# A change to a kernel

A Trainium2 kernel in raw Bass. Each change is traced through the code before it is run; then its result is given, and at the end why.

## The inputs

From the reference program:

~~~python
kernel_name = 'mk_gnn_resnorm_d4_gnn_r32_0ce99b'
~~~

The reference program's inputs, by name, type and shape:

~~~text
x: float32 [3125, 128]
src: int32 [50000]
dst: int32 [50000]
edge_attr_128: float32 [50000, 128]
edge_attr_4: float32 [50000, 4]
edge_attr_8: float32 [50000, 8]
edge_type_32: int32 [50000]
node_type_16: int32 [3125]
L0_gnn_Wk: float32 [2, 16, 128, 128]
L0_gnn_Wq: float32 [2, 16, 128, 128]
L0_gnn_Wv: float32 [2, 16, 128, 128]
L0_gnn_Wa: float32 [2, 16, 128, 128]
L0_gnn_Watt: float32 [2, 8, 32, 16, 16]
L0_gnn_Wmsg: float32 [2, 8, 32, 16, 16]
L0_gnn_pri: float32 [2, 8, 32]
L0_gnn_skip: float32 [2, 16]
L0_gnn_ln_g: float32 [2, 128]
L0_gnn_ln_b: float32 [2, 128]
L0_gnn_ff_w: float32 [128, 128]
L0_gnn_ff_b: float32 [128]
L1_gnn_We: float32 [128, 128]
L1_gnn_be: float32 [128]
L1_gnn_W1: float32 [256, 128]
L1_gnn_b1: float32 [128]
L1_gnn_W2: float32 [128, 128]
L1_gnn_b2: float32 [128]
L2_gnn_W_up_s: float32 [32, 32]
L2_gnn_W_up_v: float32 [32, 32]
L2_gnn_A1: float32 [8, 64]
L2_gnn_b1: float32 [64]
L2_gnn_A2: float32 [64, 64]
L2_gnn_b2: float32 [64]
L2_gnn_A3: float32 [64, 128]
L2_gnn_W_out_s: float32 [64, 32]
L2_gnn_W_out_v: float32 [64, 32]
L3_gnn_W1: float32 [128, 128]
L3_gnn_b1: float32 [128]
L3_gnn_g1: float32 [128]
L3_gnn_bt1: float32 [128]
L3_gnn_W2: float32 [128, 128]
L3_gnn_b2: float32 [128]
L3_gnn_g2: float32 [128]
L3_gnn_bt2: float32 [128]
~~~

## The kernel

This version passes the check below. Parts that the changes do not touch are left out, as marked.

~~~python
# ... lines 1 to 7 stand in the diff
P = 128
N, E = 3125, 50000
NT = -(-N // P)
NP = NT * P
W = 512
# ... lines 13 to 16 left out
NC = NP // CH
TILES = EP // P
STREAMS, BLOCK, SEEK = 56, 8, 8
TURNS, BLOCKS = TILES // STREAMS, STREAMS // BLOCK
EARLY_TURNS = 13
SEEKS = (range(13, 30), range(30, TILES // SEEK))
COUNTS = {"qkv0": range(0, 24), "tab0": range(24, 152), "att0": range(152, 176), "upd0": range(176, 196),
          "qkv1": range(196, 220), "tab1": range(220, 348), "att1": range(348, 372), "upd1": range(372, TILES)}
EXT = N + 1
# ... lines 26 to 31 stand in the diff
PIECES = 16
FIRST_WIPES = 12
EARLY_WIPES = 21
# ... lines 35 to 38 left out
CHUNK = 4
# ... lines 40 to 45 left out
    def sb(self, name, shape, dt=F32):
        return self.stack.enter_context(self.nc.sbuf_tensor(f"{self.tag}_{name}", shape, dt))
    def ps(self, name, shape=(P, W)):
        return self.stack.enter_context(self.nc.psum_tensor(f"{self.tag}_{name}", list(shape), F32))
    def sem(self, name):
        s = self.nc.alloc_semaphore(f"{self.tag}_{name}")
        self.sems.append(s)
        return s
# ... lines 54 to 77 left out
def at(q, k, d):
    return q + (k + d) // 4, (k + d) % 4
def linked(eng, sem):
    return linked_from(eng, sem, 0)
def linked_from(eng, sem, begins):
    done = [begins]
    def link(ins):
        done[0] += 1
        ins.then_inc(sem, 1)
        eng.wait_ge(sem, done[0])
    return link
def constants(nc, K):
    with Stage(nc, "cst") as s:
# ... lines 91 to 93 left out
        head, tile, part = s.sb("head", [P, P], I32), s.sb("tile", [P, HS], I32), s.sb("part", [P, 1], I32)
        headf, tilef = s.sb("headf", [P, P]), s.sb("tilef", [P, HS])
        low, high = s.sb("low", [P, 1], I32), s.sb("high", [P, 1], I32)
# ... lines 97 to 99 left out
        def _(pool):
# ... lines 101 to 115 left out
            link(nc.gpsimd.iota(part[:, :], pattern=[[0, 1]], base=0, channel_multiplier=1))
# ... lines 117 to 120 left out
        def _(dve):
            dve.wait_ge(made, 15)
            done = [15]
            def link(ins):
# ... lines 125 to 130 stand in the diff
            link(nc.vector.tensor_scalar(high[:, :], part[:, :], 3, None, ALU.arith_shift_right))
            link(nc.vector.tensor_copy(lowf[:, :], low[:, :]))
            link(nc.vector.tensor_copy(highf[:, :], high[:, :]))
# ... lines 134 to 137 left out
def prepare(nc, K, D, hx, w):
    C = EP // P
    with Stage(nc, "idx") as s:
        searchable, typed, loaded, tiles_in, fetched, wiper, formed, opened, made = (
            s.sem(x) for x in ("searchable", "typed", "loaded", "tiles_in", "fetched", "wiper", "formed", "opened", "made"))
        marked, ranked, counted, celled, degreed, sought = (
            s.sem(x) for x in ("marked", "ranked", "counted", "celled", "degreed", "sought"))
# ... lines 145 to 147 left out
        based, placed_rows, kinded, alphaed, gated, numbered, blank, sent, filled, rows_in = (
            s.sem(x) for x in ("based", "placed_rows", "kinded", "alphaed", "gated", "numbered", "blank", "sent", "filled", "rows_in"))
# ... lines 150 to 153 left out
        bias = s.sb("bias", [P, C], BF16)
# ... lines 155 to 184 left out
        bank, shift, place, base, kind, alpha = (s.ps(x) for x in ("bank", "shift", "place", "base", "kind", "alpha"))
        S = search_space(s)
# ... lines 187 to 190 left out
        def _(sp):
            sp.wait_ge(wiper, 1)
            for i in range(2):
                part = slice(i * SLOTS // 2, (i + 1) * SLOTS // 2)
                sp.dma_start(slots_d[:, part, :], K.zero[:, 0:SLOTS // 2 * ROW].rearrange("p (t d) -> p t d", d=ROW)).then_inc(blank, 16)
# ... lines 196 to 200 left out
        def _(act):
# ... lines 202 to 218 left out
            act.dma_start(D.start_bias.rearrange("(p c) -> p c", p=P), bias[:, :]).then_inc(marks_out, 16)
# ... lines 220 to 223 left out
            nc.scalar.activation(K.rank_own[:, :, :].rearrange("p j g -> p (j g)"), bank[:, 0:TILES], ACT.Copy).then_inc(kept, 1)
# ... lines 225 to 227 left out
            for l in range(LAYERS):
                nc.scalar.activation(gates[:, l, :], gate[:, l:l + 1].broadcast_to([NTYPES, P]), ACT.Copy).then_inc(gated, 1)
            load_projection(nc, K, D, act, 0, w)
            act.wait_ge(degreed, 1)
            with nc.allow_non_contiguous_dma(reason="one number of each node"):
                act.dma_start(D.degree.rearrange("(t p) -> p t", p=P), K.degree[:, :]).then_inc(stored, 16)
# ... lines 234 to 238 left out
        def _(pool):
            nc.gpsimd.iota(node_i[:, :], pattern=[[P, NT]], base=0, channel_multiplier=1).then_inc(fetched, 1)
            nc.gpsimd.memset(K.zero[:, :], 0.0).then_inc(wiper, 1)
            nc.gpsimd.iota(ids[:, :], pattern=[[1, SLOTS]], base=0, channel_multiplier=0).then_inc(numbered, 1)
# ... lines 243 to 267 left out
        def _(pe):
# ... lines 269 to 286 left out
            pe.wait_ge(counted, 1)
# ... lines 288 to 293 left out
        def _(dve):
# ... lines 295 to 328 left out
            dve.wait_ge(numbered, 2)
# ... lines 330 to 364 left out
            dve.sem_inc(counted, 1)
# ... lines 366 to 384 left out
            for i in range(EARLY_TURNS):
                search(nc, K, dve, S, i, i)
            dve.wait_ge(filled, 16)
# ... lines 388 to 399 stand in the diff
        sp.dma_start(rows[:, i * WIPE:(i + 1) * WIPE], K.zero[:, 0:WIPE]).then_inc(K.cleared, 16)
def load_chunks(nc, K, D, sp):
    short, whole = (G - (CHUNKS - 1) * CHUNK) * J * HEADS, (CHUNKS - 1) * CHUNK * W
# ... lines 403 to 407 left out
def search_space(s):
    S = Names()
    S.sought, S.weighed, S.counted, S.placed = (s.sem(x) for x in ("s_sought", "s_weighed", "s_counted", "s_placed"))
    S.seek = [s.ps(f"seek{u}") for u in range(2)]
    S.equal = [s.sb(f"equal{u}", [P, P]) for u in range(2)]
    S.found, S.again, S.away = (s.sb(x, [P, SEEK]) for x in ("found", "again", "away"))
    return S
def lay_cells(nc, K, pe, S, i, turn):
    half = SEEK // 2
    for h in range(2):
        if i >= 1:
            pe.wait_ge(S.weighed, (2 * (i - 1) + h + 1) * half)
        for j in range(half):
            col = turn * SEEK + h * half + j
            last = nc.tensor.transpose(S.seek[h][:, j * P:(j + 1) * P], K.cell[:, col:col + 1].broadcast_to([P, P]), K.ident[:, :])
        last.then_inc(S.sought, 1)
def search(nc, K, dve, S, i, turn):
    half = SEEK // 2
    for k in range(SEEK):
        col = turn * SEEK + k
        if k % half == 0:
            dve.wait_ge(S.sought, 2 * i + k // half + 1)
        if k == 0 and i >= 1:
            dve.wait_ge(S.counted, 5 * i)
        if i * SEEK + k >= 2:
            dve.wait_ge(S.weighed, i * SEEK + k - 1)
        nc.vector.scalar_tensor_tensor(S.equal[k % 2][:, :], S.seek[k // half][:, k % half * P:(k % half + 1) * P],
                                       K.cell[:, col:col + 1], K.before[:, :], ALU.is_equal, ALU.mult,
# ... lines 436 to 442 stand in the diff
    nc.vector.tensor_tensor(S.away[:, :], K.spare[:, turn * SEEK % STREAMS:turn * SEEK % STREAMS + SEEK], K.cell[:, part], ALU.subtract).then_inc(S.counted, 1)
    dve.wait_ge(S.counted, 5 * i + 3)
    nc.vector.tensor_tensor(S.away[:, :], S.away[:, :], S.again[:, :], ALU.mult).then_inc(S.counted, 1)
    dve.wait_ge(S.counted, 5 * i + 4)
    nc.vector.tensor_tensor(S.away[:, :], S.away[:, :], K.cell[:, part], ALU.add).then_inc(S.counted, 1)
    dve.wait_ge(S.counted, 5 * i + 5)
    nc.vector.tensor_copy(K.place[:, part], S.away[:, :]).then_inc(S.placed, 1)
# ... lines 450 to 455 left out
def project(nc, K, D, l, hx, w, wk, wv, rows, outs, seeks, turns):
    M = 3 * P
    n, tiles, RO = SLOTS // J, -(-NT // J), 4
    with Stage(nc, f"qkv{l}") as s:
# ... lines 460 to 466 left out
        acc = [s.ps(f"acc{j}") for j in range(J)]
# ... lines 468 to 470 left out
        S = search_space(s)
# ... lines 472 to 492 left out
        def _(pool):
            nc.gpsimd.memset(wk[:, :, :], 0.0).then_inc(w_zeroed, 1)
            nc.gpsimd.memset(wv[:, :, :], 0.0).then_inc(w_zeroed, 1)
            if l == 0:
                pool.wait_ge(K.wiped, 16 * (3 * NT - 1))
# ... lines 498 to 540 left out
        def _(act):
            def turn_out(k):
# ... lines 543 to 545 left out
                nc.scalar.activation(turn[k % 2][:, :], flip[k % 2][:, :], ACT.Copy).then_inc(copied, 1)
# ... lines 547 to 572 left out
def update(nc, K, D, l, hx, store, next_w, turns):
# ... lines 574 to 576 left out
    with Stage(nc, f"upd{l}") as s:
# ... lines 578 to 580 left out
        less, mixed, counted, summed, rooted, over, shifted, normed, graded, stored = (
# ... lines 582 to 595 left out
        acc = [s.ps(f"acc{u}") for u in range(2)]
        STACK, R, FEATS = P // 16, 2, 4
# ... lines 598 to 614 left out
        def part(k):
# ... lines 616 to 701 left out
        def _(act):
# ... lines 703 to 727 left out
            def root(r):
                act.wait_ge(summed, HALF * (r + 1))
                nc.scalar.activation(sd[:, half(r)], mv[:, half(r), 1:2].rearrange("p j o -> p (j o)"), ACT.Sqrt,
                                     bias=K.eps[:, 0:1]).then_inc(rooted, 1)
# ... lines 732 to 824 left out
def first_rows(nc, K, D, tag, x, out):
    with Stage(nc, tag) as s:
# ... lines 827 to 830 left out
        h_turned, h_copied, mapped, added, counted, summed, rooted, over, normed = (
# ... lines 832 to 845 left out
        acc, res = ([s.ps(f"{x}{u}") for u in range(2)] for x in ("acc", "res"))
# ... lines 847 to 874 left out
        def _(pe):
# ... lines 876 to 896 left out
            def join(k):
# ... lines 898 to 910 left out
                for j in range(m):
                    at = slice(j * P, (j + 1) * P)
# ... lines 913 to 927 left out
        def _(act):
# ... lines 929 to 938 left out
            for k in range(n):
# ... lines 940 to 953 left out
                nc.scalar.activation(sd[u][:, 0:m], mv[u][:, 0:m, 1:2].rearrange("p j o -> p (j o)"), ACT.Sqrt,
                                     bias=K.eps[:, 0:1]).then_inc(rooted, 1)
# ... lines 956 to 1011 left out
def next_rows(nc, K, D, tag, x, cols=None, weight=None, through=None, rows=None, scale=None, dram=None, final=None):
    with Stage(nc, tag) as s:
        n = -(-NT // J)
        sums_in = [s.sem(f"sums_in{k}") for k in range(n)]
        loaded, mapped, split, held, added, counted, summed, rooted, over, normed = (
# ... lines 1017 to 1029 left out
        acc, res = ([s.ps(f"{x}{u}") for u in range(2)] for x in ("acc", "res"))
# ... lines 1031 to 1103 left out
        def _(act):
            def copy_x(k):
# ... lines 1106 to 1109 left out
                nc.scalar.activation(x_turn[u][:, 0:size], x_flip[u][:, 0:size], ACT.Copy).then_inc(x_copied, 1)
            for k in range(n + 1):
                if k >= 1 and through is not None:
                    copy_x(k - 1)
                if k < n:
# ... lines 1115 to 1118 left out
                    nc.scalar.activation(sd[u][:, 0:m], mv[u][:, 0:m, 1:2].rearrange("p j o -> p (j o)"), ACT.Sqrt,
                                         bias=K.eps[:, 0:1]).then_inc(rooted, 1)
# ... lines 1121 to 1126 left out
        def _(dve):
# ... lines 1128 to 1148 left out
            for k in range(n):
# ... lines 1150 to 1164 left out
                last.then_inc(counted, 1)
                dve.wait_ge(counted, k + 1)
# ... lines 1167 to 1174 left out
                nc.vector.reciprocal(rs[u][:, 0:m], sd[u][:, 0:m]).then_inc(over, 1)
# ... lines 1176 to 1178 left out
                if k >= 1 and through is not None:
                    keep(k - 1)
            if through is not None:
                keep(n - 1)
def adjacency(nc, K, D, tag, rows, out, spare, low_part, relu_bias=None, prepare=None, residual=None, residual_bias=None):
    R = 4
    with Stage(nc, tag) as s:
# ... lines 1186 to 1192 stand in the diff
        span_high, span_low, marks = s.sb("span_high", [STREAMS, P], F32R), s.sb("span_low", [STREAMS, P], F32R), s.sb("marks", [STREAMS, N + N % 2], F32R)
        topped, halved, spanned = s.sem("topped"), s.sem("halved"), s.sem("spanned")
        col = s.sb("col", [P, 1])
        n = -(-N // W)
        acc = [s.ps(f"acc{c}") for c in range(n)]
        ext = s.ps("ext")
        zeroed, weights_in, made = s.sem("zeroed"), s.sem("weights_in"), s.sem("made")
        up, *down = prepare or (None,)
        tmp = [s.sb(f"tmp{i}", [P, 32]) for i in range(2)]
        bias_in, biased, root_made, scale_made, scale_out = (
            s.sem(x) for x in ("bias_in", "biased", "root_made", "scale_made", "scale_out"))
        next_bias = s.sb("next_bias", [P, P])
        root = s.sb("root", [P, NT])
        out_scale = 1.0 / (10.0 * (2 * 32) ** 0.5)
        matrix = D.matrix[0:NP * AW, :].rearrange("(t p c) o -> t p (c o)", p=P, c=AW)
        block = s.block()
        def part(c):
            return slice(c * W, min(N, c * W + W))
# ... lines 1211 to 1224 stand in the diff
                if i == R - 1 and residual is not None:
                    sp.dma_start(next_bias[:, :], residual_bias.partition_broadcast(P)).then_inc(bias_in, 16)
                if i == R and prepare is not None:
                    sp.wait_ge(scale_made, 1)
                    with nc.allow_non_contiguous_dma(reason="one number of each node"):
                        sp.dma_start(D.scale.rearrange("(t p) -> p t", p=P), K.isd_rows[:, :]).then_inc(scale_out, 16)
                if i == R - 1 and prepare is not None:
# ... lines 1232 to 1240 left out
            if prepare is not None:
                sp.wait_ge(scale_out, 16)
        @block.gpsimd
        def _(pool):
            nc.gpsimd.iota(ids, pattern=[[1, N + N % 2]], base=0, channel_multiplier=0).then_inc(numbered, 1)
            nc.gpsimd.memset(out[:, N:NP], 0.0).then_inc(padded, 1)
            pool.wait_ge(padded, 1)
            if prepare is not None:
                for m in (up, *down, *tmp):
                    nc.gpsimd.memset(m[:, :], 0.0).then_inc(zeroed, 1)
        @block.tensor
# ... lines 1252 to 1264 stand in the diff
                    last.then_inc(ended, 1)
                for own in (high, low):
                    for c in range(n):
                        if i == NT - 1 and own is low and c == 0:
                            pe.wait_ge(taken, 1)
                            nc.tensor.transpose(ext[0:STREAMS, P:2 * P], ends[:, :], K.ident[:, :]).then_inc(tipped, 1)
                        last = add(i, c, own)
                last.then_inc(used, 1)
            pe.wait_ge(copied, 1)
            pe.wait_ge(hot, 1)
            for c in range(n):
                m = even(c).stop - even(c).start
                nc.tensor.matmul(acc[c][:, 0:m], span_high[:, :], marks[:, even(c)], start=False, stop=False)
# ... lines 1278 to 1295 stand in the diff
                link(nc.vector.tensor_scalar(down[0][0:32, 0:32], tmp[0][0:32, :], out_scale, None, ALU.mult))
                for i in range(3):
                    blk = slice(32 + 32 * i, 64 + 32 * i)
# ... lines 1299 to 1304 stand in the diff
            nc.vector.tensor_copy(span_high[:, :], ext[0:STREAMS, P:2 * P]).then_inc(spanned, 1)
            dve.wait_ge(spanned, 1)
            nc.vector.tensor_tensor(span_low[:, :], ext[0:STREAMS, P:2 * P], span_high[:, :].bitcast(F32), ALU.subtract).then_inc(copied, 1)
            if relu_bias is None:
                for c in range(n):
                    dve.wait_ge(summed, c + 1)
                    nc.vector.tensor_tensor(out[:, part(c)], acc[c][:, 0:part(c).stop - part(c).start], K.isd[:, part(c)],
                                            ALU.mult).then_inc(done, 1)
# ... lines 1313 to 1322 stand in the diff
                    nc.scalar.activation(out[:, part(c)], acc[c][:, 0:part(c).stop - part(c).start], ACT.Relu,
                                         bias=col[:, 0:1]).then_inc(done, 1)
def count_tiles(nc, K, D, pool, tiles, added):
    for n, col in enumerate(tiles):
# ... lines 1327 to 1329 left out
        nc.gpsimd.indirect_dma_start(D.matrix, bass.IndirectOffsetOnAxis(ap=K.place[:, col:col + 1], axis=0),
                                     K.count[:, col:col + 1], None, compute_op=ALU.add).then_inc(added[b % BLOCKS], 16)
# ... lines 1332 to 1334 left out
def relation_table(nc, K, D, tag, wk, wv, key, value, query, turns, mark_chunks):
    Q = 4
    with Stage(nc, tag) as s:
# ... lines 1338 to 1341 left out
        part = [s.sb(f"part{q}", [P, RELS // Q, 2 * P]) for q in range(Q)]
# ... lines 1343 to 1368 left out
        def _(sp):
            sp.dma_start(D.query_nodes.rearrange("(t p) d -> p t d", p=P), query[:, :, 0:P]).then_inc(query_out, 16)
            def tile(t):
                for q in range(Q):
                    sp.wait_ge(evac_low, t * 8 + 2 * q + 2)
                    sp.wait_ge(evac_high, t * 8 + 2 * q + 2)
                    sp.dma_start(table[bass.ds(t, 1), :, q * 8:q * 8 + 8, :].rearrange("t p r d -> (t p) r d"),
                                 part[q][:, :, :]).then_inc(stored[q], 16)
# ... lines 1377 to 1403 left out
        def _(act):
            def load(t, u):
                if not (isinstance(t, int) and t < 2):
                    act.wait_ge(product, (t - 1) * 16)
                nc.scalar.activation(kv[u][:, 0, :], key[:, bass.ds(t * P, P)], ACT.Copy).then_inc(node_in, 1)
                nc.scalar.activation(kv[u][:, 1, :], value[:, bass.ds(t * P, P)], ACT.Copy).then_inc(node_in, 1)
            def tile(t, u):
                for c in range(8):
# ... lines 1412 to 1416 left out
                    nc.scalar.activation(quad_columns(c // 2, 2 + c % 2),
                                         bank[c // 2 % 2 * 4 + 2 + c % 2][:, :].rearrange("p (n r d) -> p n r d", n=2, d=QUAD),
                                         ACT.Copy).then_inc(evac_high, 1)
# ... lines 1420 to 1436 left out
def attention(nc, K, D, tag, l, spare, turns):
# ... lines 1438 to 1440 left out
    with Stage(nc, tag) as s:
# ... lines 1442 to 1455 left out
        bias, same = K.chunk_bias, K.chunk_same
# ... lines 1457 to 1484 left out
        decay, share, own, past, peer, mine, less_own = (x[:, 0:TILES] for x in hall[3:10])
# ... lines 1486 to 1611 left out
        def _(act):
# ... lines 1613 to 1626 left out
            def weigh(h):
# ... lines 1628 to 1631 left out
                at = h % CHUNK * J * HEADS
# ... lines 1633 to 1685 left out
        def _(dve):
# ... lines 1687 to 1692 left out
            def score(g):
# ... lines 1694 to 1703 left out
                at = g % CHUNK * J * HEADS
                nc.vector.tensor_reduce(logit[c % 2][:, at:at + J * HEADS], prod[g % 2][:, :, :].rearrange("p j (n d) -> p (j n) d", d=HS),
                                        AX.X, ALU.add).then_inc(reduced, 1)
            def find_top(c):
                n, u = width(c), c % 2
                at = slice(c * P, (c + 1) * P)
# ... lines 1710 to 1713 left out
                nc.vector.tensor_tensor_scan(rise[0:n, :], bias[0:n, at], pt[u][0:n, 0:P], -BIG, ALU.add, ALU.max).then_inc(rising, 1)
# ... lines 1715 to 1717 left out
                nc.vector.tensor_tensor_scan(top[u][0:n, ::-1], bias[0:n, after][:, ::-1], rise[0:n, ::-1], -BIG, ALU.add, ALU.max).then_inc(topped, 1)
# ... lines 1719 to 1722 left out
            def count_up(c):
                n, u = width(c), c % 2
                at = slice(c * P, (c + 1) * P)
# ... lines 1726 to 1729 left out
                nc.vector.tensor_tensor_scan(tally[u][0:n, 1, :], same[0:n, at], weight[u][0:n, :], 0.0, ALU.mult, ALU.add).then_inc(tallied, 1)
# ... lines 1731 to 1739 left out
            def share_out(h):
# ... lines 1741 to 1744 left out
                at = h % CHUNK * J * HEADS
# ... lines 1746 to 1791 left out
            for i, (here, run) in enumerate(((first_sum, run_sum), (first_den, run_den))):
                nc.vector.tensor_tensor(here, here, own, ALU.mult).then_inc(opened, 1)
# ... lines 1794 to 1807 left out
def graph_layers(nc, K, D, tag, x, first, sums, normal, low_part, diagonal):
    R = 4
    with Stage(nc, tag) as s:
        cells_in = [s.sem(f"cells_in{r}") for r in range(R)]
        used, ended, taken, tipped, copied, summed, evened, counted, pooled, rooted, coined = (
# ... lines 1813 to 1819 stand in the diff
        lows = [low_part[:, :].rearrange("p (t d) -> p t d", d=P), s.sb("low1", [P, NT, P], F32R)]
        span_high, span_low, marks = s.sb("span_high", [STREAMS, P], F32R), s.sb("span_low", [STREAMS, P], F32R), s.sb("marks", [STREAMS, N + N % 2], F32R)
        topped, halved, spanned = s.sem("topped"), s.sem("halved"), s.sem("spanned")
        ends = s.sb("ends", [P, STREAMS])
        n, steps = -(-N // W), -(-NT // J)
# ... lines 1825 to 1830 left out
        acc = [s.ps(f"acc{c}") for c in range(n)]
        ext = s.ps("ext")
        matrix = D.matrix[0:NP * AW, :].rearrange("(t p c) o -> t p (c o)", p=P, c=AW)
        block = s.block()
        def part(c):
            return slice(c * W, min(N, c * W + W))
        def whole(c):
# ... lines 1838 to 1844 stand in the diff
            return acc[n - 2 + k % 2]
        @block.sync
        def _(sp):
            for l in range(2):
                for i, v in enumerate(D.l3[l][1:]):
                    sp.dma_start(cols[:, l, i:i + 1], v.rearrange("(p o) -> p o", o=1)).then_inc(cols_in, 16)
# ... lines 1851 to 1857 stand in the diff
                        sp.dma_start(next_shift[:, :], D.l3[1][3].partition_broadcast(P)).then_inc(shift_in, 16)
        @block.gpsimd
        def _(pool):
            nc.gpsimd.iota(ids, pattern=[[1, N + N % 2]], base=0, channel_multiplier=0).then_inc(numbered, 1)
            nc.gpsimd.memset(sums[:, N:NP], 0.0).then_inc(padded, 1)
            pool.wait_ge(padded, 1)
        @block.tensor
        def _(pe):
            def add(l, i, own, c):
                m = even(c).stop - even(c).start
                if l and i == 0 and own is highs[l]:
# ... lines 1869 to 1884 stand in the diff
                        last.then_inc(ended, 1)
                    for own in (highs[l], lows[l]):
                        for c in range(n):
                            if i == NT - 1 and own is lows[l] and c == 0:
                                pe.wait_ge(taken, l + 1)
                                nc.tensor.transpose(ext[0:STREAMS, P:2 * P], ends[:, :], K.ident[:, :]).then_inc(tipped, 1)
                            last = add(l, i, own, c)
                    last.then_inc(used, 1)
                pe.wait_ge(copied, l + 1)
                pe.wait_ge(hot, 1)
                for c in range(n):
                    m = even(c).stop - even(c).start
                    nc.tensor.matmul(acc[c][:, 0:m], span_high[:, :], marks[:, even(c)], start=False, stop=False)
                    nc.tensor.matmul(acc[c][:, 0:m], span_low[:, :], marks[:, even(c)], start=False, stop=True).then_inc(summed, 1)
                if l == 0:
                    pe.wait_ge(weight_in, 16)
                    pe.wait_ge(evened, n)
                    for k in range(steps):
# ... lines 1903 to 1907 left out
                                                    weight[:, :], start=True, stop=True)
                        last.then_inc(mapped, 1)
        @block.scalar
# ... lines 1911 to 1918 stand in the diff
                act.wait_ge(padded, 1)
                for c in range(n):
                    if l == 0:
                        nc.scalar.activation(normal[:, whole(c)], sums[:, whole(c)], ACT.Relu,
                                             scale=gain[:, 0:1], bias=off[:, 0:1]).then_inc(lit, 1)
                        if c >= 2:
                            act.wait_ge(kept, c - 1)
                            nc.scalar.activation(highs[1][:, tiles(c - 2), :], second[:, tiles(c - 2), :], ACT.Copy).then_inc(topped, 1)
                    elif c % 2 == 0:
                        nc.scalar.activation(normal[:, whole(c)], sums[:, whole(c)], ACT.Identity, bias=off[:, 1:2]).then_inc(lit, 1)
                if l == 0:
                    for k in range(steps - 2, steps):
                        act.wait_ge(kept, k + 1)
# ... lines 1932 to 1949 stand in the diff
                nc.vector.tensor_copy(span_high[:, :], ext[0:STREAMS, P:2 * P]).then_inc(spanned, 1)
                dve.wait_ge(spanned, l + 1)
                nc.vector.tensor_tensor(span_low[:, :], ext[0:STREAMS, P:2 * P], span_high[:, :].bitcast(F32), ALU.subtract).then_inc(copied, 1)
                for c in range(n):
                    m = part(c).stop - part(c).start
                    dve.wait_ge(summed, l * n + c + 1)
                    nc.vector.tensor_tensor(sums[:, part(c)], acc[c][:, 0:m], K.isd[:, part(c)], ALU.mult).then_inc(evened, 1)
                    if c >= 1:
                        dve.wait_ge(evened, l * n + c)
                        nc.vector.bn_stats(stat[:, l, c - 1, :], sums[:, part(c - 1)]).then_inc(counted, 1)
                dve.wait_ge(evened, l * n + n)
                nc.vector.bn_stats(stat[:, l, n - 1, :], sums[:, part(n - 1)]).then_inc(counted, 1)
# ... lines 1962 to 1967 stand in the diff
                dve.wait_ge(rooted, l + 1)
                link(nc.vector.reciprocal(rs[:, l:l + 1], sd[:, l:l + 1]))
                link(nc.vector.tensor_tensor(gain[:, l:l + 1], rs[:, l:l + 1], scale, ALU.mult))
                if l == 0:
                    link(nc.vector.scalar_tensor_tensor(off[:, 0:1], off[:, 0:1], gain[:, 0:1], shift, ALU.mult, ALU.add))
                    for k in range(steps):
                        dve.wait_ge(mapped, k + 1)
                        m = tiles(k).stop - tiles(k).start
                        nc.vector.tensor_tensor(second[:, tiles(k), :], bank(k)[:, 0:m * P].rearrange("p (t d) -> p t d", d=P),
                                                K.isd_rows[:, tiles(k)].unsqueeze(2).broadcast_to([P, m, P]), ALU.mult).then_inc(kept, 1)
                        if k >= 1:
                            halve(1, k - 1, second)
                    halve(1, steps - 1, second)
# ... lines 1981 to 1984 left out
def messages(nc, K, D, tag, down):
    RR, RS, RO = 8, 8, 6
    with Stage(nc, tag) as s:
# ... lines 1988 to 2083 left out
        def _(act):
# ... lines 2085 to 2091 left out
            def copy_up(g):
                for n in range(2):
# ... lines 2094 to 2096 left out
                    nc.scalar.activation(un[g % 2][n][:, :], pu[n][:, :], ACT.Copy).then_inc(upcopied, 1)
            def copy_out(g):
# ... lines 2099 to 2102 left out
                nc.scalar.activation(out[k][:, :, :].rearrange("p j d -> p (j d)"), pback[:, :], ACT.Copy).then_inc(copied, 1)
# ... lines 2104 to 2169 left out
def build(nc, D, out):
    def dram(name, shape, dt=F32):
        return nc.dram_tensor(name, shape, dt).ap()
    D.same = dram("same", (EP,), U8)
    D.start_bias = dram("start_bias", (EP,), BF16)
    D.rank = dram("rank", (EP,), U8)
    D.query_nodes = dram("query_nodes", (NP, P))
# ... lines 2177 to 2183 stand in the diff
    D.rows = dram("rows", (NP, P))
    D.slots = dram("slots", (SLOTS * P, ROW))
    D.qkv = dram("qkv", (SLOTS * P, 3 * P))
    D.h_slots = dram("h_slots", (SLOTS * P, P))
    D.hidden = dram("hidden", (P, EP // 2))
    K = Names()
    with ExitStack() as stack:
        def sb(name, shape, dt=F32, st=stack):
            return st.enter_context(nc.sbuf_tensor(name, shape, dt))
        K.ident, K.mean, K.spread = (sb(x, [P, P]) for x in ("ident", "meanm", "spread"))
        K.mask16 = sb("mask16", [P, HS])
        K.eps, K.ones, K.pid = sb("eps", [P, 1]), sb("ones", [P, 1]), sb("pid", [P, 1])
        K.end, K.start = sb("end", [P, NT], I32), sb("start", [P, NT], I32)
# ... lines 2197 to 2203 stand in the diff
        wide = sb("a", [P, NP])
        a = wide[:, 0:NP]
        with ExitStack() as inner:
            hx = sb("hx", [P, SLOTS, ROW], st=inner)
            K.end_slot = sb("end_slot", [P, SLOTS], I32, st=inner)
            K.kvrow, K.first_node, K.first_end = sb("kvrow", [P, TILES], I32, st=inner), sb("first_node", [G, J], I32, st=inner), sb("first_end", [G, J], I32, st=inner)
            K.rank_own, K.link, K.cont = sb("rank_own", [P, J, G], st=inner), sb("link", [P, TILES], st=inner), sb("cont", [P, TILES], st=inner)
            K.chunk_bias, K.chunk_same = (sb(x, [P, CHUNKS * P + 1], BF16, st=inner) for x in ("chunk_bias", "chunk_same"))
            K.kinds, K.alpha = sb("kinds", [P, SLOTS // J], I32, st=inner), sb("alpha", [P, LAYERS, SLOTS], st=inner)
            K.cleared, K.wiped, K.chunked = (nc.alloc_semaphore(x) for x in ("cleared", "wiped", "chunked"))
            K.zero = wide
# ... lines 2215 to 2230 left out
            nc.clear_and_free_semaphores([K.cleared, K.wiped, K.chunked])
# ... lines 2232 to 2245 left out
        K.isd, diagonal = sb("isd", [P, NP]), sb("diagonal", [P, P])
# ... lines 2247 to 2286 left out
    D = Names()
    for name, a in arrays.items():
        ap = nc.dram_tensor(f"in_{name}", a.shape, mybir.dt.from_np(a.dtype), kind="ExternalInput").ap()
        D.__dict__[name] = ap
    D.l3 = [(D.L3_gnn_W1, D.L3_gnn_b1, D.L3_gnn_g1, D.L3_gnn_bt1), (D.L3_gnn_W2, D.L3_gnn_b2, D.L3_gnn_g2, D.L3_gnn_bt2)]
# ... lines 2292 to 2295 left out
~~~

## The check

Each version is built for the chip and then run in the instruction-level simulator with its race detector on. The run must end, and the outputs must be finite and agree with the reference within bounds. A version can fail by a data race, a semaphore race, a deadlock, NaN or inf, wrong values, a read of memory that it has not written, or a refusal by the build. The simulator fills memory that was never written with NaN and refuses most reads of bytes that still belong to an earlier tile.

## Change 1, to the kernel above

~~~diff
--- before.py
+++ after.py
@@ -1,7 +1,8 @@
 from contextlib import ExitStack
 import concourse.bass as bass
 import concourse.mybir as mybir
-F32, I32, BF16, U8, F32R = mybir.dt.float32, mybir.dt.int32, mybir.dt.bfloat16, mybir.dt.uint8, mybir.dt.float32r
+F32, I32, BF16, F16, U8, F32R = (
+    mybir.dt.float32, mybir.dt.int32, mybir.dt.bfloat16, mybir.dt.float16, mybir.dt.uint8, mybir.dt.float32r)
 ALU = mybir.AluOpType
 ACT = mybir.ActivationFunctionType
 AX = mybir.AxisListType
@@ -26,6 +27,7 @@
 AW = -(-(EXT + STREAMS) // 32) * 32
 NTYPES, RELS, HEADS, HS, LAYERS = 16, 32, 8, 16, 2
 SLOTS = 40
+CUT = 1536
 BIG = 1.0e30
 FAR = 1.0e6
 QUAD = 2 * HS
@@ -125,6 +127,7 @@
                 done[0] += 1
                 ins.then_inc(made, 1)
                 dve.wait_ge(made, done[0])
+            link(nc.vector.tensor_copy(K.ident16[:, :], K.ident[:, :]))
             link(nc.vector.tensor_copy(K.pid[:, :], pid[:, :]))
             link(nc.vector.tensor_copy(K.spare[:, :], spare[:, :]))
             link(nc.vector.tensor_scalar(low[:, :], part[:, :], HEADS - 1, None, ALU.bitwise_and))
@@ -388,12 +391,13 @@
             link(nc.vector.tensor_copy(K.end_slot[:, :], hx[:, :, P:P + 1].rearrange("p t o -> p (t o)")))
 def wipe_matrix(nc, K, D, sp, rows):
     cells = D.matrix[0:NP * AW, :].rearrange("(k p c) o -> k p (c o)", p=P, c=AW)
+    blank = K.zero[:, :].bitcast(F16)
     for i in rows:
         own = slice(i * P, min(N, i * P + P))
         if i:
-            sp.dma_start(cells[i][:, 0:own.start], K.zero[:, 0:own.start]).then_inc(K.wiped, 16)
-        sp.dma_start(cells[i][:, own], K.ident[:, 0:own.stop - own.start]).then_inc(K.wiped, 16)
-        sp.dma_start(cells[i][:, own.stop:AW], K.zero[:, own.stop:AW]).then_inc(K.wiped, 16)
+            sp.dma_start(cells[i][:, 0:own.start], blank[:, 0:own.start]).then_inc(K.wiped, 16)
+        sp.dma_start(cells[i][:, own], K.ident16[:, 0:own.stop - own.start]).then_inc(K.wiped, 16)
+        sp.dma_start(cells[i][:, own.stop:AW], blank[:, own.stop:AW]).then_inc(K.wiped, 16)
 def clear_queries(nc, K, D, sp, pieces):
     rows = D.query_rows.rearrange("(p c) d -> p (c d)", p=P)
     for i in pieces:
@@ -436,7 +440,7 @@
                                        accum_out=S.found[:, k:k + 1]).then_inc(S.weighed, 1)
     part = slice(turn * SEEK, (turn + 1) * SEEK)
     dve.wait_ge(S.weighed, (i + 1) * SEEK)
-    nc.vector.tensor_copy(K.count[:, part], S.found[:, :]).then_inc(S.counted, 1)
+    nc.vector.tensor_scalar(K.count[:, part], S.found[:, :], 256.0, None, ALU.min).then_inc(S.counted, 1)
     nc.vector.tensor_scalar(S.again[:, :], S.found[:, :], 256.0, None, ALU.is_ge).then_inc(S.counted, 1)
     if i >= 1:
         dve.wait_ge(S.placed, i)
@@ -1186,7 +1190,9 @@
         cells_in = [s.sem(f"cells_in{r}") for r in range(R)]
         used, ended, taken, tipped, copied, summed, numbered, hot, loaded, done, padded = (
             s.sem(x) for x in ("used", "ended", "taken", "tipped", "copied", "summed", "numbered", "hot", "loaded", "done", "padded"))
-        cells = [s.sb(f"cells{r}", [P, AW]) for r in range(R)]
+        cells = [s.sb(f"cells{r}", [P, AW], F16) for r in range(R)]
+        counts = [s.sb(f"counts{r}", [P, AW], F32R) for r in range(2)]
+        left, right = s.sem("left"), s.sem("right")
         ids = spare[0:STREAMS, 0:N + N % 2].bitcast(I32)
         ends = s.sb("ends", [P, STREAMS])
         high, low = s.sb("high", [P, NT, P], F32R), low_part[:, :].rearrange("p (t d) -> p t d", d=P)
@@ -1211,14 +1217,24 @@
         def tiles(k):
             return slice(k * J, min(NT, k * J + J))
         steps = -(-NT // J)
-        counts = [cell[:, :].bitcast(F32R) for cell in cells]
+        def widen_left(dve, t):
+            if t >= 2:
+                dve.wait_ge(used, t - 1)
+            dve.wait_ge(cells_in[t % R], 16 * (t // R + 1))
+            nc.vector.tensor_copy(counts[t % 2][:, 0:CUT], cells[t % R][:, 0:CUT]).then_inc(left, 1)
+        def widen_right(act, t):
+            if t >= 2:
+                act.wait_ge(used, t - 1)
+            act.wait_ge(cells_in[t % R], 16 * (t // R + 1))
+            nc.scalar.activation(counts[t % 2][:, CUT:AW], cells[t % R][:, CUT:AW], ACT.Copy).then_inc(right, 1)
         def even(c):
             return slice(c * W, min(N + N % 2, c * W + W))
         @block.sync
         def _(sp):
             for i in range(NT):
                 if i >= R:
-                    sp.wait_ge(used, i - R + 1)
+                    sp.wait_ge(left, i - R + 1)
+                    sp.wait_ge(right, i - R + 1)
                 sp.dma_start(cells[i % R][:, :], matrix[i]).then_inc(cells_in[i % R], 16)
                 if i == 0 and relu_bias is not None:
                     sp.dma_start(col[:, :], relu_bias.rearrange("(p o) -> p o", o=1)).then_inc(loaded, 16)
@@ -1252,13 +1268,14 @@
         def _(pe):
             def add(i, c, own):
                 m = even(c).stop - even(c).start
-                return nc.tensor.matmul(acc[c][:, 0:m], own[:, i, :], counts[i % R][:, even(c)],
+                return nc.tensor.matmul(acc[c][:, 0:m], own[:, i, :], counts[i % 2][:, even(c)],
                                         start=i == 0 and own is high, stop=False)
             def add_ends(i):
-                nc.tensor.matmul(ext[:, 0:STREAMS], high[:, i, :], counts[i % R][:, EXT:EXT + STREAMS], start=i == 0, stop=False)
-                return nc.tensor.matmul(ext[:, 0:STREAMS], low[:, i, :], counts[i % R][:, EXT:EXT + STREAMS], start=False, stop=i == NT - 1)
+                nc.tensor.matmul(ext[:, 0:STREAMS], high[:, i, :], counts[i % 2][:, EXT:EXT + STREAMS], start=i == 0, stop=False)
+                return nc.tensor.matmul(ext[:, 0:STREAMS], low[:, i, :], counts[i % 2][:, EXT:EXT + STREAMS], start=False, stop=i == NT - 1)
             for i in range(NT):
-                pe.wait_ge(cells_in[i % R], 16 * (i // R + 1))
+                pe.wait_ge(left, i + 1)
+                pe.wait_ge(right, i + 1)
                 pe.wait_ge(halved, i // J + 1)
                 last = add_ends(i)
                 if i == NT - 1:
@@ -1278,18 +1295,24 @@
                 nc.tensor.matmul(acc[c][:, 0:m], span_low[:, :], marks[:, even(c)], start=False, stop=True).then_inc(summed, 1)
         @block.vector
         def _(dve):
-            dve.wait_ge(numbered, 1)
             for k in range(steps):
                 dve.wait_ge(topped, k + 1)
                 nc.vector.tensor_tensor(low[:, tiles(k), :], rows[:, tiles(k), :], high[:, tiles(k), :].bitcast(F32), ALU.subtract).then_inc(halved, 1)
+                widen_left(dve, k)
+                if k == 0 and prepare is not None:
+                    dve.wait_ge(root_made, 1)
+                    nc.vector.reciprocal(K.isd_rows[:, :], root[:, :]).then_inc(scale_made, 1)
+            dve.wait_ge(numbered, 1)
             nc.vector.tensor_scalar(marks[:, :], ids, K.last[:, 0:1], None, ALU.is_equal).then_inc(hot, 1)
+            for i in range(steps, 10):
+                widen_left(dve, i)
             if residual is not None:
                 dve.wait_ge(bias_in, 16)
                 nc.vector.tensor_tensor(residual[:, :, :], residual[:, :, :], next_bias[:, :].unsqueeze(1).broadcast_to([P, NT, P]),
                                         ALU.add).then_inc(biased, 1)
+            for i in range(10, 16):
+                widen_left(dve, i)
             if prepare is not None:
-                dve.wait_ge(root_made, 1)
-                nc.vector.reciprocal(K.isd_rows[:, :], root[:, :]).then_inc(scale_made, 1)
                 dve.wait_ge(weights_in, 16 * 12)
                 link = linked(dve, made)
                 link(nc.vector.tensor_scalar(up[:, :], up[:, :], 32 ** -0.5, None, ALU.mult))
@@ -1299,6 +1322,8 @@
                     link(nc.vector.tensor_scalar(down[0][blk, blk], tmp[0][blk, :], out_scale, None, ALU.mult))
                     link(nc.vector.tensor_scalar(down[1][0:32, blk], tmp[1][0:32, :], out_scale, None, ALU.mult))
                     link(nc.vector.tensor_scalar(down[1][blk, 0:32], tmp[1][blk, :], out_scale * 3 ** -0.5, None, ALU.mult))
+            for i in range(16, NT):
+                widen_left(dve, i)
             dve.wait_ge(ended, 1)
             nc.vector.tensor_copy(ends[:, :], ext[:, 0:STREAMS]).then_inc(taken, 1)
             dve.wait_ge(tipped, 1)
@@ -1313,10 +1338,13 @@
         if relu_bias is not None:
             @block.scalar
             def _(act):
+                if prepare is not None:
+                    nc.scalar.activation(root[:, :], K.degree[:, :], ACT.Sqrt, bias=K.ones[:, 0:1]).then_inc(root_made, 1)
                 for k in range(steps):
                     nc.scalar.activation(high[:, tiles(k), :], rows[:, tiles(k), :], ACT.Copy).then_inc(topped, 1)
-                if prepare is not None:
-                    nc.scalar.activation(root[:, :], K.degree[:, :], ACT.Sqrt, bias=K.ones[:, 0:1]).then_inc(root_made, 1)
+                    widen_right(act, k)
+                for i in range(steps, NT):
+                    widen_right(act, i)
                 act.wait_ge(loaded, 16)
                 for c in range(n):
                     act.wait_ge(summed, c + 1)
@@ -1813,7 +1841,9 @@
             s.sem(x) for x in ("used", "ended", "taken", "tipped", "copied", "summed", "evened", "counted", "pooled", "rooted", "coined"))
         numbered, hot, padded, cols_in, weight_in, shift_in, biased, warmed, lit, mapped, kept, moved = (
             s.sem(x) for x in ("numbered", "hot", "padded", "cols_in", "weight_in", "shift_in", "biased", "warmed", "lit", "mapped", "kept", "moved"))
-        cells = [s.sb(f"cells{r}", [P, AW]) for r in range(R)]
+        cells = [s.sb(f"cells{r}", [P, AW], F16) for r in range(R)]
+        counts = [s.sb(f"counts{r}", [P, AW], F32R) for r in range(2)]
+        left, right = s.sem("left"), s.sem("right")
         second = s.sb("second", [P, NT, P])
         ids = normal[0:STREAMS, 0:N + N % 2].bitcast(I32)
         highs = [s.sb(f"high{l}", [P, NT, P], F32R) for l in range(2)]
@@ -1838,7 +1868,16 @@
             return slice(c * W, min(NP, c * W + W))
         def tiles(k):
             return slice(k * J, min(NT, k * J + J))
-        counts = [cell[:, :].bitcast(F32R) for cell in cells]
+        def widen_left(dve, t):
+            if t >= 2:
+                dve.wait_ge(used, t - 1)
+            dve.wait_ge(cells_in[t % R], 16 * (t // R + 1))
+            nc.vector.tensor_copy(counts[t % 2][:, 0:CUT], cells[t % R][:, 0:CUT]).then_inc(left, 1)
+        def widen_right(act, t):
+            if t >= 2:
+                act.wait_ge(used, t - 1)
+            act.wait_ge(cells_in[t % R], 16 * (t // R + 1))
+            nc.scalar.activation(counts[t % 2][:, CUT:AW], cells[t % R][:, CUT:AW], ACT.Copy).then_inc(right, 1)
         def even(c):
             return slice(c * W, min(N + N % 2, c * W + W))
         def bank(k):
@@ -1851,7 +1890,8 @@
                 for i in range(NT):
                     t = l * NT + i
                     if t >= R:
-                        sp.wait_ge(used, t - R + 1)
+                        sp.wait_ge(left, t - R + 1)
+                        sp.wait_ge(right, t - R + 1)
                     sp.dma_start(cells[t % R][:, :], matrix[i]).then_inc(cells_in[t % R], 16)
                     if l == 0 and i == R - 1:
                         sp.dma_start(weight[:, :], D.l3[1][0]).then_inc(weight_in, 16)
@@ -1869,16 +1909,17 @@
                     pe.wait_ge(evened, c + 1)
                     if c >= n - 2:
                         pe.wait_ge(kept, steps)
-                return nc.tensor.matmul(acc[c][:, 0:m], own[:, i, :], counts[(l * NT + i) % R][:, even(c)],
+                return nc.tensor.matmul(acc[c][:, 0:m], own[:, i, :], counts[(l * NT + i) % 2][:, even(c)],
                                         start=i == 0 and own is highs[l], stop=False)
             def add_ends(l, i):
-                at = counts[(l * NT + i) % R][:, EXT:EXT + STREAMS]
+                at = counts[(l * NT + i) % 2][:, EXT:EXT + STREAMS]
                 nc.tensor.matmul(ext[:, 0:STREAMS], highs[l][:, i, :], at, start=i == 0, stop=False)
                 return nc.tensor.matmul(ext[:, 0:STREAMS], lows[l][:, i, :], at, start=False, stop=i == NT - 1)
             for l in range(2):
                 for i in range(NT):
                     t = l * NT + i
-                    pe.wait_ge(cells_in[t % R], 16 * (t // R + 1))
+                    pe.wait_ge(left, t + 1)
+                    pe.wait_ge(right, t + 1)
                     pe.wait_ge(halved, l * steps + i // J + 1)
                     last = add_ends(l, i)
                     if i == NT - 1:
@@ -1911,8 +1952,16 @@
         def _(act):
             for k in range(steps):
                 nc.scalar.activation(highs[0][:, tiles(k), :], first[:, tiles(k), :], ACT.Copy).then_inc(topped, 1)
+                widen_right(act, k)
             nc.scalar.activation(warm[:, :], K.ones[:, :], ACT.Sqrt).then_inc(warmed, 1)
+            for t in range(steps, NT + 1):
+                widen_right(act, t)
             for l in range(2):
+                if l == 0:
+                    widen_right(act, NT + 1)
+                else:
+                    for t in range(NT + 2, 2 * NT):
+                        widen_right(act, t)
                 act.wait_ge(pooled, l + 1)
                 nc.scalar.activation(sd[:, l:l + 1], mv[:, l, 1:2], ACT.Sqrt, bias=K.eps[:, 0:1]).then_inc(rooted, 1)
                 act.wait_ge(coined, 5 if l == 0 else 7)
@@ -1932,18 +1981,26 @@
                         nc.scalar.activation(highs[1][:, tiles(k), :], second[:, tiles(k), :], ACT.Copy).then_inc(topped, 1)
         @block.vector
         def _(dve):
-            dve.wait_ge(numbered, 1)
             def halve(l, k, rows):
                 dve.wait_ge(topped, l * steps + k + 1)
                 nc.vector.tensor_tensor(lows[l][:, tiles(k), :], rows[:, tiles(k), :], highs[l][:, tiles(k), :].bitcast(F32), ALU.subtract).then_inc(halved, 1)
             for k in range(steps):
                 halve(0, k, first)
+                widen_left(dve, k)
+            dve.wait_ge(numbered, 1)
             nc.vector.tensor_scalar(marks[:, :], ids, K.last[:, 0:1], None, ALU.is_equal).then_inc(hot, 1)
+            for t in range(steps, 10):
+                widen_left(dve, t)
             dve.wait_ge(shift_in, 16)
             nc.vector.tensor_tensor(x[:, :, :], x[:, :, :], next_shift[:, :].unsqueeze(1).broadcast_to([P, NT, P]), ALU.add).then_inc(biased, 1)
+            link = linked(dve, coined)
+            for t in range(10, NT + 1):
+                widen_left(dve, t)
             dve.wait_ge(cols_in, 48 * 2)
-            link = linked(dve, coined)
             for l in range(2):
+                if l:
+                    for t in range(NT + 2, 2 * NT):
+                        widen_left(dve, t)
                 dve.wait_ge(ended, l + 1)
                 nc.vector.tensor_copy(ends[:, :], ext[:, 0:STREAMS]).then_inc(taken, 1)
                 dve.wait_ge(tipped, l + 1)
@@ -1962,6 +2019,8 @@
                 dve.wait_ge(counted, (l + 1) * n)
                 nc.vector.bn_aggr(mv[:, l, :], stat[:, l, :, :].rearrange("p c s -> p (c s)")).then_inc(pooled, 1)
                 dve.wait_ge(pooled, l + 1)
+                if l == 0:
+                    widen_left(dve, NT + 1)
                 bias, scale, shift = (cols[:, l, i:i + 1] for i in range(3))
                 link(nc.vector.tensor_tensor(mean[:, l:l + 1], mv[:, l, 0:1], bias, ALU.add))
                 link(nc.vector.tensor_tensor(off[:, l:l + 1], bias, mean[:, l:l + 1], ALU.subtract))
@@ -2177,7 +2236,7 @@
     D.degree = dram("degree", (NP,))
     D.scale = dram("scale", (NP,))
     D.query_rows = dram("query_rows", (EP, P))
-    D.matrix = dram("matrix", (NP * AW + (STREAMS + SEEK) * P, 1))
+    D.matrix = dram("matrix", (NP * AW + (STREAMS + SEEK) * P, 1), F16)
     D.table = dram("table", (NP * RELS, 2 * P))
     D.att_sums = dram("att_sums", (EP, P + HEADS))
     D.sums = dram("sums", (EP, P))
@@ -2197,7 +2256,8 @@
         K.degree, K.has = sb("degree_sb", [P, NT]), sb("has", [P, NT])
         K.all_ones = sb("all_ones", [P, P])
         K.before, K.upto, K.spare = sb("before", [P, P]), sb("upto", [P, P]), sb("spare", [P, STREAMS + SEEK])
-        K.cell, K.count, K.place = sb("cell", [P, TILES]), sb("count", [P, TILES]), sb("place", [P, TILES], I32)
+        K.cell, K.count, K.place = sb("cell", [P, TILES]), sb("count", [P, TILES], F16), sb("place", [P, TILES], I32)
+        K.ident16 = sb("ident16", [P, P], F16)
         K.last = sb("last", [STREAMS, 1])
         K.isd_rows, K.slot = sb("isd_rows", [P, NT]), sb("slot", [P, NT], I32)
         constants(nc, K)
~~~

### Trace

1. Hunks in order.
- The dtype line gains `F16`, and `CUT = 1536` is new.
- `constants` adds a linked DVE copy `K.ident` to `K.ident16`.
- `wipe_matrix` sends fp16 `blank` and `K.ident16`.
- `search` writes `K.count` through `min 256`.
- `adjacency`: four fp16 `cells`, two F32R `counts`, semaphores `left`/`right`, helpers `widen_left`/`widen_right`; SP and PE waits are changed, and DVE and ACT work is reordered.
- `graph_layers`: the same scheme over 50 trips.
- `build`: `D.matrix` and `K.count` become F16, and `K.ident16` is allocated.

2. `constants`. Is `K.ident` final when copied? DVE first does `dve.wait_ge(made, 15)`, then starts at `done = [15]`, so later links only shift by one, inside the same closure. The lines writing `K.ident` are left out; the fifteen increments before DVE's first are not DVE's. No printed line waits on a later absolute value of `made`.

3. `wipe_matrix`. AW = ceil((3126+56)/32)*32 = 3200, and NP = 25*128 = 3200. `K.zero` is [128, 3200] fp32, so `blank` has 6400 halves; the largest slice ends at 3200. Zero bits are fp16 zero. Trip 0: `own` 0:128, then 128:3200. Trip 12: 0:1536, 1536:1664, 1664:3200. Trip 24: `own` 3072:3125 with `K.ident16[:, 0:53]`, then 3125:3200. The transfers number 2 + 24*3 = 74 = 3*NT-1, matching `pool.wait_ge(K.wiped, 16 * (3 * NT - 1))`. Both sides are F16, so SP performs no cast.

4. `search`. Could clamping spoil a legitimate count? `S.again` tests `S.found` at 256, not `K.count`, so placement is unchanged. A found value of 256 or more is moved by `S.away` to a `K.spare` cell. A value below 256 passes `min` unchanged and is exact in fp16. fp16 holds integers to 2048; a matrix cell collects edge counts plus one diagonal unit. Even the 176 pad edges in one cell (50176-50000) stay below. A spare cell sees at most TURNS = 392/56 = 7 additions of 256, 1792, far from overflow; it lies beyond `NP * AW`, which the `matrix` views exclude. The increment on `S.counted` is retained, so 5 per search still holds.

5. `count_tiles`. `D.matrix` and `K.count` are both F16, issued by GpSimd with `compute_op=ALU.add`; accumulating DMA is allowed only there, per the Trainium skill's DMA page. That page warns that an accumulate beside another access of the same bytes loses data. Does halving the element create overlap? Distinct indices still name distinct 2-byte elements; the `added[b % BLOCKS]` increments are the same and their waits are left out. Indices reach 10,240,000+8192, below 2^24, and count elements.

6. Space. In each stage, cells were 4*3200*4 = 51200 bytes per partition. Now 4*3200*2 = 25600 plus 2*3200*4 = 25600, again 51200. Persistent: `K.count` drops from 1568 to 784 bytes, and `K.ident16` adds 256. No growth.

7. Operands. DVE `tensor_copy` and ACT `Copy` write F32R SBUF tiles from F16 SBUF, so the matmul operands come from F32R writes. `high` by ACT and `span_high` by DVE are the existing F32R products. Left covers 0:1536 (three banks' columns), right 1536:3200, including `EXT:EXT+STREAMS` = 3126:3182. The two writers are disjoint and every read column is written. PSUM remains seven `acc` plus `ext`.

8. Adjacency ring. Trips 0 and 1 fill both `counts`. Trip 2 waits `used >= 1`, which tile 0's last matmul posts; matmuls complete in program order, so all of tile 0's reads are over. Trip 12 waits 11, i.e. tile 10, same slot 0. Trip 24 waits 23. PE waits `left`/`right` t+1, posted in trip order by each FIFO engine. SP for tile 4 waits `left >= 1` and `right >= 1`, so both readers of `cells[0]` are finished and have passed `cells_in[0] >= 16` before the next increment can occur. Tile 24 needs 21 of each.

9. Adjacency deadlock? J = 4 by the 512-wide grouping, steps = 7. DVE at k does `halve`, then `widen_left(k)`, needing tile k-2 used; that tile needs `halved >= (k-2)//4+1`, at most k+1, already posted. ACT posts `topped` k+1 before its `widen_right(k)`, which also needs only tile k-2. At k = 0 DVE waits `root_made`, ACT's new first instruction, reading `K.degree` and `K.ones`. SP at i = 4 waits `scale_made`, posted after DVE trip 0. DVE trips are 0-6, 7-9, 10-15, 16-24, none missing. `bias_in` and the weight loads are issued at i = 3, before SP needs ring space. `ended` comes after `left >= 25`, and DVE has posted 25 by then; `taken` and `tipped` follow.

10. The `numbered` wait moved. The first reader of `ids` is `marks`, and `dve.wait_ge(numbered, 1)` stands directly before it. `low` has its own storage `low_part`; were it over `ids`, it would already destroy the iota before `marks`. `isd_rows` is written earlier, but its printed SP reader waits `scale_made`. The residual addition comes after every `topped` wait, so a possible alias with `rows` has no remaining reader on ACT.

11. `graph_layers` order. ACT trips: 0-6, 7-25, 26, 27-49. DVE trips: 0-6, 7-9, 10-25, 26 after `pooled`, 27-49. Trip 25 waits `used >= 24`, available before layer 0's last tile finishes. Trip 26 waits 25, which needs `taken`; DVE posts that before its trip 26, and ACT's early trip 26 holds nothing DVE needs before `pooled`. PE's last layer-0 tile needs only 25 of each.

12. Layer 1. Trip 27 waits `used >= 26`, tile 25, slot 1. Tile 25 needs `left`/`right` 26, `halved` 8, `evened`, and `kept` 7. DVE has finished `halve(1, ...)` for all steps before its l = 1 trips; ACT has posted all `topped` before its own. SP tile 29 needs `left >= 26`; tile 30 needs 27, met after trip 26. Trip 49 waits 48. DVE then takes `ended >= 2`. No cycle appears.

13. Other moved reads: `normal` shares bytes with `ids`. ACT writes it after `coined` 5, a DVE link following `marks`; `hot` does not enter. `linked(dve, coined)` emits nothing where it stands, and `cols_in` is still waited before `cols` is read. `shift_in` is issued at t = 3, before DVE trips 7-9 require tiles beyond.

14. Weighing. No fault is met. The riskiest access is the overwrite of `counts[t % 2]` while PE streams the other slot; `wait_ge(used, t - 1)` closes it, and `wait_ge(left, t - R + 1)` with its `right` twin closes the DMA ring. Residual doubt lies in omitted users of `D.matrix`, `K.count` and the writer of `K.ident`. The forecast is a pass.

Verdict before the run: it passes the check (chance of passing: 86 in 100).

### Result

The version passed the check. It also gave the right result on a Trainium2 chip.

## Why change 1 passed

A near version deadlocked:

~~~text
DeadlockException: Deadlock detected!
simulate(): machine quiescent with 5 timeline(s) still parked — deadlock:
  Core 0: DVE waits for SP, SP waits for DVE.
  The program has branches, so an instruction said to be still to come may never run.
  Core 0: DVE is stuck at I-37740 (EventSemaphore, just before kernel.py:1875): gcn_cols_in (Sem118) is 48 and must be >= 96. SP I-36380 (DMACopy, kernel.py:1889) would add 16, but comes 22 instructions after I-36348, where SP is stuck; 2 more instructions would add to it.
[cut]
~~~

From that version to this one:

~~~diff
--- before.py
+++ after.py
@@ -1994,8 +1994,8 @@
             dve.wait_ge(shift_in, 16)
             nc.vector.tensor_tensor(x[:, :, :], x[:, :, :], next_shift[:, :].unsqueeze(1).broadcast_to([P, NT, P]), ALU.add).then_inc(biased, 1)
-            dve.wait_ge(cols_in, 48 * 2)
             link = linked(dve, coined)
             for t in range(10, NT + 1):
                 widen_left(dve, t)
+            dve.wait_ge(cols_in, 48 * 2)
             for l in range(2):
                 if l:
~~~

The easiest place to break is DVE's wait for both layers' columns in `graph_layers`. SP issues three `cols` transfers at the head of each `l`, so the second three (48 more) stand behind all 25 layer-0 tile loads. Those loads now wait for `left` and `right`: tile 14 needs `left >= 11`, tile 24 needs 21.

In the near version `dve.wait_ge(cols_in, 48 * 2)` stood before `for t in range(10, NT + 1)`. DVE had then posted only trips 0 to 9, so `left` was 10. SP stops, likely at tile 14's wait on `left` (the message names the instruction, not the semaphore). The message agrees: `gcn_cols_in (Sem118) is 48 and must be >= 96`, and the next SP increment comes after the point where SP is stuck.

Here the wait follows that loop. DVE's trips up to 25 post `left` to 26, and ACT posts `right` to 26 without needing `cols`. SP therefore passes tile 24 and issues the second columns. Trip 25's own tile load even stands behind them in SP's program. The rule comes from the code and the message: a wait must not precede work that its producer's queue needs in order to reach the increment.

The trace in hindsight. The forecast was right. Steps 8, 11 and 12 decided it: ring counts and trips 7 to 25. The trace did not follow the wait that decides the near version. Step 13 says only that `cols_in` "is still waited before `cols` is read" and never asks where SP issues layer 1's columns. 

Steps 2, 4, 5 and 9 lean on omitted lines: the writer of `K.ident`, EP and TILES (392), the `added` waits, and J = 4. The pass settles those doubts for the simulator and this input, and the chip run gave the right result too. Neither pass bounds fp16 cell counts for other inputs.

To carry over. When DMA ring reuse comes to depend on a compute engine's own progress, check each other DMA wait on that engine: find where the issuing queue places that transfer, and count how many ring trips the engine must post before the queue gets there.
